# A change to a kernel

A Trainium2 kernel in raw Bass. Each change is traced through the code before it is run; then its result is given, and at the end why.

## The inputs

From the reference program:

~~~python
kernel_name = 'mk_prb_d2_jaxref_r8_a6a3e3'
~~~

The reference program's inputs, by name, type and shape:

~~~text
L0_attn_u: float32 [4, 256, 512]
L0_attn_Lambda_ri: float32 [64, 2]
L0_attn_p_ri: float32 [64, 2]
L0_attn_q_ri: float32 [64, 2]
L0_attn_Vc_ri: float32 [64, 64, 2]
L0_attn_Ct_ri: float32 [1, 64, 2]
L0_attn_Bp: float32 [64, 1]
L0_attn_D: float32 [1]
L0_attn_log_step: float32 [1]
L0_ffn_W_gate: float32 [1376, 512]
L0_ffn_W_up: float32 [1376, 512]
L0_ffn_W_down: float32 [512, 1376]
L1_attn_wq: float32 [512, 6144]
L1_attn_wkv: float32 [512, 8256]
L1_attn_wo: float32 [4096, 512]
L1_ffn_W_base: float32 [512, 512]
L1_ffn_b_base: float32 [512]
L1_ffn_W_gate: float32 [8, 512]
L1_ffn_W_thr: float32 [512]
L1_ffn_b_thr: float32 [1]
L1_ffn_A_w: float32 [8, 16, 512]
L1_ffn_B_w: float32 [8, 512, 16]
~~~

## The kernel

This version passes the check below. Parts that the changes do not touch are left out, as marked.

~~~python
from contextlib import ExitStack
import concourse.bass as bass
from concourse import mybir
P = 128
F32 = mybir.dt.float32
F32R = mybir.dt.float32r
ALU = mybir.AluOpType
ACT = mybir.ActivationFunctionType
AX_X = mybir.AxisListType.X
BATCH, SEQ, DM = 4, 256, 512
TOK = BATCH * SEQ
NT = TOK // P
KD = DM // P
HALF = TOK // 2
TH = NT // 2
FF = 1376
NF = (FF + P - 1) // P
# ... lines 18 to 25 left out
WC = DM + ER + NE + 2
CUT = 384
EPS = 1e-5
NEG = -1e30
MAX_THRESHOLD, SCALING = 0.125, 2.0
AHEAD = [("Q", 0, 0), ("K", 0, 0), ("V", 0), ("V", 1)]
# ... lines 32 to 36 left out
for _p, _unit in enumerate([("Q", 2, 0), ("K", 2, 0), ("Q", 2, 1), ("K", 2, 1),
                            ("Q", 3, 0), ("K", 3, 0), ("Q", 3, 1), ("K", 3, 1)], 5):
    START += [("S", _p), ("T", _p - 1), _unit, ("O", _p - 1)]
GROUP = START + [
    ("S", 13), ("T", 12), ("Q", 4, 0), ("O", 12),
    ("S", 14), ("T", 13), ("K", 4, 0), ("O", 13),
    ("S", 15), ("T", 14), ("V", 8), ("O", 14), ("W", 0), ("T", 15), ("V", 9), ("O", 15)] + [("W", t) for t in range(NT)][1:]
LAST_GROUP = START + [
    ("S", 13), ("T", 12), ("A", 0), ("O", 12),
    ("S", 14), ("T", 13), ("A", 1), ("A", 2), ("O", 13),
    ("S", 15), ("T", 14), ("A", 3), ("O", 14), ("A", 4), ("T", 15), ("A", 5), ("O", 15), ("A", 6), ("A", 7)] + [
    ("B", t) for t in range(NT)]
def units(steps):
# ... lines 50 to 55 stand in the diff
          ("N", 14), ("N", 15)]
LAST_SPLITS = [s for s in SPLITS if s[0] != "v" and s not in (("q", 4), ("k", 4))]
NQK = 2 * GH
NVO = GH + KD
RING = 2
def matmul3(nc, out, w_hi, w_lo, x_hi, x_lo, first, last):
    nc.tensor.matmul(out, w_hi, x_hi, start=first, stop=False)
    nc.tensor.matmul(out, w_hi, x_lo, start=False, stop=False)
    return nc.tensor.matmul(out, w_lo, x_hi, start=False, stop=last)
def as_f32(ap):
    return ap.bitcast(F32)
def layer0(nc, sem, shared, ins, ffn_sb, expert_sb, small_sb):
    acc, xT_hi, xT_lo, ident, ident_dram, banks, y_done = shared
    (x, w_gu, w_down, lam, p_ri, q_ri, ct, vc, bp, d_skip, log_step, om_rows, om_cols, tables,
     w_comb, b_base, b_thr, w_expb) = ins
    G, D = 0, 4
    (hT_hi, hT_lo, gu_stage, gu_hi, gu_lo, wd_stage, wd_hi, wd_lo, work, toep_hi, toep_lo, tab) = ffn_sb
    wc_hi, wc_lo, wb_hi, wb_lo, s4, hwT_hi, hwT_lo, uv_place = expert_sb
    uv = uv_place[:, 0:2 * KD * P].rearrange("p (a t j) -> p a t j", a=2, t=KD)
    vcs, bps, sm, ex, exi, bb, vv, omc, cs, A, dsk, st, mv, ln, gt = small_sb
    cos_t = tab[:, 0:KD * DM].rearrange("p (t l) -> p t l", t=KD)
    sin_t = tab[:, KD * DM:].rearrange("p (t l) -> p t l", t=KD)
    wc_stage = tab[:, 0:KD * WC].rearrange("p (k n) -> p k n", k=KD)
    wb_stage = tab[:, KD * WC:KD * WC + DM]
# ... lines 80 to 85 left out
    x_loaded = [sem(f"x_loaded{t}") for t in range(NT)]
# ... lines 87 to 91 left out
    wc_loaded = sem("wc_loaded")
    bias_loaded = sem("bias_loaded")
    gu_hi_done = sem("gu_hi_done")
    gu_ready = sem("gu_ready")
    gu_used = sem("gu_used")
# ... lines 97 to 100 left out
    h_lo_done = sem("h_lo_done")
    wd_hi_done = sem("wd_hi_done")
    wd_ready = sem("wd_ready")
    wd_used = sem("wd_used")
    var_done = sem("var_done")
    sd_done = sem("sd_done")
    xn_done = sem("xn_done")
    xT_done = sem("xT_done")
# ... lines 109 to 114 stand in the diff
    uv_done = sem("uv_done")
    toep_done = sem("toep_done")
    toep_copied = sem("toep_copied")
    toep_masked = sem("toep_masked")
    toep_ready = sem("toep_ready")
    x1_done = sem("x1_done")
    comb_hi_done = sem("comb_hi_done")
    comb_ready = sem("comb_ready")
    base_done = sem("base_done")
    hg_done = sem("hg_done")
    base_added = sem("base_added")
# ... lines 126 to 135 left out
    def ffn_tiles(eng, half, body, first=0, end=NF // 2 + 1):
        if first < min(end, NF // 2):
            with eng.Fori(first, min(end, NF // 2)) as it:
                for j in range(2):
                    n = half * NF + j
                    body(it * 2 + j, n % 2, it + n // 2)
        if end > NF // 2:
            n = half * NF + NF - 1
            body(NF - 1, n % 2, n // 2)
    def sync_program(sp):
        def load_x(t):
            sp.dma_start(acc[:, t, :], x[t * P:(t + 1) * P, :]).then_inc(x_loaded[t], 16)
        def load_gu(f, i, seen):
            sp.wait_ge(gu_ready, seen * 2 + i + 1)
# ... lines 150 to 153 left out
        ffn_tiles(sp, 0, load_gu, 0, 1)
        for t in range(TH, NT):
# ... lines 156 to 158 left out
        sp.dma_start(sm[:, 8:9], log_step.partition_broadcast(NS)).then_inc(s4_loaded, 16)
        sp.dma_start(vcs[:, :], vc).then_inc(s4_loaded, 16)
        sp.dma_start(bps[:, :], bp.partition_broadcast(NS)).then_inc(s4_loaded, 16)
        sp.dma_start(om, om_rows.partition_broadcast(NS)).then_inc(s4_loaded, 16)
        sp.dma_start(omc[:, :, :], om_cols).then_inc(s4_loaded, 16)
        sp.dma_start(dsk[:, 0:1], d_skip.partition_broadcast(P)).then_inc(s4_loaded, 16)
        sp.dma_start(bias, b_base.partition_broadcast(P)).then_inc(bias_loaded, 16)
        sp.dma_start(dsk[:, 1:2], b_thr.partition_broadcast(P)).then_inc(bias_loaded, 16)
        ffn_tiles(sp, 0, load_gu, 1, 2)
        sp.dma_start(tab[:, :], tables).then_inc(tab_loaded, 16)
        for half in range(2):
            ffn_tiles(sp, half, load_gu, 0 if half else 2)
            for c in range(NF):
                n = half * NF + c
                if n >= 2:
                    sp.wait_ge(wd_ready, n - 1)
                sp.dma_start(wd_stage[:, n % 2], w_down[c]).then_inc(wd_loaded[n % 2], 16)
        sp.wait_ge(toep_done, 1)
        sp.dma_start(wc_stage, w_comb.rearrange("k p n -> p k n")).then_inc(wc_loaded, 16)
        sp.dma_start(wb_stage, w_expb).then_inc(wc_loaded, 16)
        sp.wait_ge(comb_ready, KD + 1)
        sp.wait_ge(xT_done, 2 * NT)
    def gpsimd_program(pool):
        for half in range(2):
            def split_gu(f, i, seen):
                n = seen * 2 + i
                pool.wait_ge(gu_loaded[i], seen * 16 + 16)
                pool.wait_ge(gu_used, n + 1)
                pool.sem_inc(wait_passed, 1)
                nc.gpsimd.tensor_scalar(gu_hi[:, i], gu_stage[:, i], 1.0, 1.0, ALU.mult, ALU.mult).then_inc(gu_hi_done, 1)
# ... lines 189 to 195 stand in the diff
                pool.wait_ge(wd_loaded[i], 16 * (n // 2 + 1))
                if n >= 2:
                    pool.wait_ge(wd_used, n - 1)
                nc.gpsimd.tensor_scalar(wd_hi[:, i], wd_stage[:, i], 1.0, 1.0, ALU.mult, ALU.mult).then_inc(wd_hi_done, 1)
# ... lines 200 to 215 stand in the diff
        pool.wait_ge(bias_loaded, 32)
        for t in range(NT):
            pool.wait_ge(xn_done, NT + t + 1)
            nc.gpsimd.tensor_tensor(acc[:, t, :], acc[:, t, :], bias, ALU.add).then_inc(bias_added, 1)
# ... lines 220 to 228 stand in the diff
            nc.scalar.activation(xT_hi[:, :, t * P:(t + 1) * P],
                                 banks[:, bank, :].rearrange("p (k n) -> p k n", k=KD),
                                 ACT.Copy).then_inc(xT_hi_done, 1)
        def ffn(half):
            def silu_tile(f, i, seen):
                n = seen * 2 + i
                act.wait_ge(gu_used, n + 3)
                nc.scalar.activation(work[:, i], banks[:, G + 2 * i], ACT.Silu).then_inc(silu_done, 1)
                act.wait_ge(h_done, n + 3)
                nc.scalar.activation(hT_hi[:, f], work[:, 2 + i], ACT.Copy).then_inc(h_hi_done, 1)
            ffn_tiles(act, half, silu_tile)
        def hg_copy(tiles):
            for n in tiles:
# ... lines 242 to 245 left out
                nc.scalar.activation(hg[:, t, :], banks[:, G + 2 * (n % 2) + 1, DM - CUT:WC - CUT],
                                     ACT.Copy).then_inc(hg_done, 1)
        def gate_exps(half):
            act.wait_ge(ge_in, 2 * half + 2)
            nc.scalar.activation(ge, ge, ACT.Exp).then_inc(ge_done, 1)
            nc.scalar.activation(gt[:, 1, :], gt[:, 0, :], ACT.Exp, scale=-1.0).then_inc(ge_done, 1)
        def hwT_evac(half):
            for t in range(TH):
                n = half * TH + t
                act.wait_ge(hwT_done, n + 1)
# ... lines 256 to 284 stand in the diff
        def link(ins):
            chained[0] += 1
            ins.then_inc(dve_chain, 1)
            dve.wait_ge(dve_chain, chained[0])
        nc.vector.memset(gt[:, 8, :], 1.0).then_inc(ones_set, 1)
# ... lines 290 to 317 stand in the diff
            nc.vector.tensor_tensor(xT_lo[:, :, cols], banks[:, bank, :].rearrange("p (k n) -> p k n", k=KD),
                                    as_f32(xT_hi[:, :, cols]), ALU.subtract).then_inc(xT_lo_done, 1)
        def ffn(half, between):
            def h_tile(f, i, seen):
                n = seen * 2 + i
                dve.wait_ge(silu_done, n + 1)
                nc.vector.tensor_tensor(work[:, 2 + i], banks[:, G + 2 * i + 1], work[:, i],
                                        ALU.mult).then_inc(h_done, 1)
                dve.wait_ge(h_hi_done, n + 1)
                nc.vector.tensor_tensor(hT_lo[:, f], work[:, 2 + i], as_f32(hT_hi[:, f]),
                                        ALU.subtract).then_inc(h_lo_done, 1)
            cuts = [0, *sorted(between), NF // 2 + 1]
            for first, end in zip(cuts, cuts[1:]):
                if first in between:
                    between[first]()
                ffn_tiles(dve, half, h_tile, first, end)
        one_m, one_p, w_im, dr, di, sq = (s4[0:NS, i, :] for i in range(6))
        def step_size():
# ... lines 336 to 338 left out
            link(nc.vector.tensor_scalar(n, xx, 1.4426950408889634, 1.5 * 2 ** 23, ALU.mult, ALU.add))
            link(nc.vector.tensor_scalar(n, n, -1.5 * 2 ** 23, None, ALU.add))
            link(nc.vector.scalar_tensor_tensor(r, n, -0.693359375, xx, ALU.mult, ALU.add))
            link(nc.vector.scalar_tensor_tensor(r, n, 2.12194440e-4, r, ALU.mult, ALU.add))
            nc.vector.tensor_scalar(exi[:, :], n, 127.0, 2.0 ** 23, ALU.add, ALU.mult)
            link(nc.vector.tensor_scalar(poly, r, 1 / 5040, 1 / 720, ALU.mult, ALU.add))
            for coef in (1 / 120, 1 / 24, 1 / 6, 1 / 2, 1.0, 1.0):
                link(nc.vector.tensor_scalar(poly, poly, r, coef, ALU.mult, ALU.add))
            link(nc.vector.tensor_scalar(sm[:, 9:10], poly, as_f32(exi[:, :]), 2.0, ALU.mult, ALU.mult))
        def cauchy_d():
            link(nc.vector.tensor_scalar(sm[:, 11:12], sm[:, 0:1], -1.0, None, ALU.mult))
            nc.vector.tensor_scalar(bb[:, 4:5], sm[:, 1:2], -1.0, None, ALU.mult)
            link(nc.vector.tensor_tensor(sm[:, 10:11], sm[:, 11:12], sm[:, 9:10], ALU.subtract))
            link(nc.vector.tensor_scalar(dr, one_m, sm[:, 9:10], None, ALU.mult))
            link(nc.vector.scalar_tensor_tensor(dr, one_p, sm[:, 11:12], dr, ALU.mult, ALU.add))
            link(nc.vector.scalar_tensor_tensor(dr, w_im, sm[:, 1:2], dr, ALU.mult, ALU.add))
            link(nc.vector.tensor_scalar(di, w_im, sm[:, 10:11], None, ALU.mult))
            link(nc.vector.scalar_tensor_tensor(di, one_p, bb[:, 4:5], di, ALU.mult, ALU.add))
        def cauchy_inverse():
            link(nc.vector.tensor_tensor(sq, dr, dr, ALU.mult))
            link(nc.vector.tensor_tensor(one_m, di, di, ALU.mult))
            link(nc.vector.tensor_tensor(sq, sq, one_m, ALU.add))
            link(nc.vector.reciprocal(sq, sq))
            nc.vector.tensor_tensor(dr, dr, sq, ALU.mult)
            link(nc.vector.scalar_tensor_tensor(di, di, -1.0, sq, ALU.mult, ALU.mult))
        def cauchy_numerators():
            for c in range(2):
                link(nc.vector.tensor_tensor(sq[:, 0:NS], vcs[:, c * NS:(c + 1) * NS], bps[:, :], ALU.mult))
                link(nc.vector.tensor_reduce(bb[:, 2 * c:2 * c + 1], sq[:, 0:NS], AX_X, ALU.add))
            nc.vector.tensor_copy(bb[:, 1:2], sm[:, 2:3])
            link(nc.vector.tensor_copy(bb[:, 3:4], sm[:, 3:4]))
            for n, a in enumerate((6, 4)):
                re, im = sm[:, a:a + 1], sm[:, a + 1:a + 2]
                link(nc.vector.tensor_scalar(bb[:, 5:7], bb[:, 0:2], re, None, ALU.mult))
                link(nc.vector.scalar_tensor_tensor(vv[:, 2 * n:2 * n + 2], bb[:, 2:4], im, bb[:, 5:7],
                                                    ALU.mult, ALU.add))
                link(nc.vector.tensor_scalar(bb[:, 5:7], bb[:, 0:2], im, None, ALU.mult))
                link(nc.vector.scalar_tensor_tensor(vv[:, 4 + 2 * n:6 + 2 * n], bb[:, 2:4], re, bb[:, 5:7],
                                                    ALU.mult, ALU.subtract))
# ... lines 378 to 380 left out
        def roots():
            dve.wait_ge(cauchy_done, 1)
            nc.vector.tensor_copy(A[:, :, :], banks[:, D, 0:KD * 8].rearrange("p (t c) -> p t c",
# ... lines 384 to 390 left out
            def cmul(o, u, v, t):
# ... lines 392 to 395 left out
                nc.vector.tensor_tensor(c(o), c(t), c(t + 1), ALU.subtract)
                link(nc.vector.tensor_tensor(c(o + 1), c(t + 2), c(t + 3), ALU.add))
                return c(o), c(o + 1)
            den = cmul(0, (wr, wi), a(3), 8)
            link(nc.vector.tensor_scalar(c(0), c(0), 1.0, None, ALU.add))
# ... lines 401 to 404 left out
            link(nc.vector.tensor_tensor(c(8), c(8), c(9), ALU.add))
            link(nc.vector.reciprocal(c(8), c(8)))
# ... lines 407 to 409 left out
            nc.vector.tensor_tensor(c(8), a(0)[0], quo[0], ALU.subtract)
            link(nc.vector.tensor_tensor(c(9), a(0)[1], quo[1], ALU.subtract))
            link(nc.vector.tensor_scalar(cs[:, 8:10, :], cs[:, 8:10, :], 2.0 / DM, None, ALU.mult))
        def phases():
            dve.wait_ge(tab_loaded, 16)
            for t in range(KD):
# ... lines 416 to 418 left out
                nc.vector.scalar_tensor_tensor(uv[:, 0, t], sin_t[:, t, 0:P], im, s4[:, 6, 0:P], ALU.mult, ALU.add)
                link(nc.vector.scalar_tensor_tensor(uv[:, 1, t], sin_t[:, t, 0:P], re, s4[:, 6, P:2 * P],
                                                    ALU.mult, ALU.subtract))
            dve.sem_inc(uv_done, 1)
        def toeplitz():
            dve.wait_ge(toep_done, 1)
            nc.vector.tensor_copy(s4[:, 5, :], banks[:, G + 1, :]).then_inc(toep_copied, 1)
            dve.wait_ge(toep_masked, 1)
            nc.vector.tensor_copy(s4[:, 6, P:], s4[:, 5, P:])
            nc.vector.scalar_tensor_tensor(s4[:, 6, 0:P], ident[:, :], dsk[:, 0:1], s4[:, 5, 0:P],
                                           ALU.mult, ALU.add).then_inc(toep_ready, 1)
            dve.wait_ge(toep_ready, 2)
# ... lines 431 to 441 stand in the diff
            dve.wait_ge(bias_added, n + 1)
            nc.vector.tensor_tensor(acc[:, t, 0:CUT], acc[:, t, 0:CUT], banks[:, bank, 0:CUT], ALU.add)
            nc.vector.tensor_tensor(acc[:, t, CUT:DM], acc[:, t, CUT:DM], banks[:, bank + 1, 0:DM - CUT],
                                    ALU.add).then_inc(base_added, 1)
        def gates(half):
            dve.wait_ge(hg_done, half * TH + TH)
            logits = hg[:, :, ER:ER + NE]
# ... lines 449 to 451 left out
            nc.vector.tensor_tensor(ge, logits, wide(2), ALU.subtract).then_inc(ge_in, 1)
            nc.vector.tensor_scalar(gt[:, 0, :], hg[:, :, ER + NE], dsk[:, 1:2], None, ALU.add).then_inc(ge_in, 1)
            dve.wait_ge(ge_done, 2 * half + 2)
            nc.vector.tensor_reduce(gt[:, 3, :], ge, AX_X, ALU.add)
            link(nc.vector.tensor_scalar(gt[:, 4, :], gt[:, 1, :], 1.0, None, ALU.add))
            nc.vector.reciprocal(gt[:, 5, :], gt[:, 3, :])
            link(nc.vector.reciprocal(gt[:, 6, :], gt[:, 4, :]))
            nc.vector.tensor_tensor(gw, ge, wide(5), ALU.mult)
            link(nc.vector.tensor_scalar(gt[:, 6, :], gt[:, 6, :], MAX_THRESHOLD, None, ALU.mult))
            link(nc.vector.tensor_tensor(gw, gw, wide(6), ALU.subtract))
            link(nc.vector.tensor_scalar(gw, gw, 0.0, None, ALU.max))
            link(nc.vector.tensor_reduce(gt[:, 7, :], gw, AX_X, ALU.add))
            link(nc.vector.tensor_scalar(gt[:, 8, :], gt[:, 7, :], 0.0, None, ALU.is_equal))
            link(nc.vector.tensor_tensor(gt[:, 7, :], gt[:, 7, :], gt[:, 8, :], ALU.add))
            link(nc.vector.reciprocal(gt[:, 9, :], gt[:, 7, :]))
# ... lines 467 to 475 left out
        def experts_add(half):
            for t in range(TH):
                n = half * TH + t
                dve.wait_ge(hwT_hi_done, n + 1)
                nc.vector.tensor_tensor(hwT_lo[:, t % 2], banks[:, D + t % 2, 0:P],
                                        as_f32(hwT_hi[:, t % 2]), ALU.subtract).then_inc(hwT_lo_done, 1)
                if t:
                    expert_out(n - 1)
            expert_out(half * TH + TH - 1)
        def expert_out(n):
# ... lines 486 to 507 stand in the diff
            xT_evac(NT + t, D + t - TH)
        for n in range(2, TH):
            linear_add(n)
# ... lines 511 to 519 stand in the diff
            pe.wait_ge(xn_done, n + 1)
            for k in range(KD):
                ins = nc.tensor.transpose(banks[:, bank, k * P:(k + 1) * P],
                                          work[:, n % TH, k * P:(k + 1) * P], ident[:, :])
            ins.then_inc(xT_done, 1)
        def gate_up(half):
            def tile(f, i, seen):
                n = seen * 2 + i
                pe.wait_ge(gu_ready, n + 3)
                pe.wait_ge(h_done, n + 1)
                for m in range(2):
                    for k in range(KD):
                        cols = slice(half * HALF, (half + 1) * HALF)
                        ins = matmul3(nc, banks[:, G + 2 * i + m], gu_hi[:, i, m, k], gu_lo[:, i, m, k],
                                      xT_hi[:, k, cols], xT_lo[:, k, cols], k == 0, k == KD - 1)
                ins.then_inc(gu_used, 1)
            return tile
        def down(half, chunks):
            for c in chunks:
                n = half * NF + c
                pe.wait_ge(wd_ready, n + 1)
                pe.wait_ge(h_lo_done, n + 1)
                for t in range(TH):
                    cols = slice(t * P, (t + 1) * P)
                    ins = matmul3(nc, banks[:, D + t], hT_hi[:, c, cols], hT_lo[:, c, cols],
                                  wd_hi[:, n % 2], wd_lo[:, n % 2], c == 0, False)
                ins.then_inc(wd_used, 1)
        def convolve(half):
            pe.wait_ge(toep_ready, 3)
            for t in range(half * TH, half * TH + TH):
                cols = slice(t * P, (t + 1) * P)
                for j in range(KD):
                    lo = min(j * P, DM - 2 * P)
                    src = slice(P + lo - j * P, P + DM - j * P)
                    ins = matmul3(nc, banks[:, D + t % TH, lo:DM], xT_hi[:, j, cols], xT_lo[:, j, cols],
                                  toep_hi[:, src], toep_lo[:, src], False, j == KD - 1)
                ins.then_inc(y_done, 1)
        def linear(n):
            cols = slice(n * P, (n + 1) * P)
            bank = G + 2 * (n % 2)
            pe.wait_ge(comb_ready, KD)
            pe.wait_ge(xT_lo_done, NT + max(n + 1, TH))
            if n >= 2:
                pe.wait_ge(base_added, n - 1)
            for b, part in ((bank, slice(0, CUT)), (bank + 1, slice(CUT, WC))):
                for k in range(KD):
                    ins = matmul3(nc, banks[:, b, 0:part.stop - part.start], xT_hi[:, k, cols], xT_lo[:, k, cols],
                                  wc_hi[:, k, part], wc_lo[:, k, part], k == 0, k == KD - 1)
            ins.then_inc(base_done, 1)
        def experts(half):
            for t in range(TH + 1):
                n = half * TH + t
                if t < TH:
# ... lines 573 to 575 left out
                    nc.tensor.transpose(banks[:, D + t % 2, 0:P], hw[:, t, :], ident[:, :]).then_inc(hwT_done, 1)
                if t:
                    expert_product(n - 1)
        def expert_product(n):
            i = n % 2
            pe.wait_ge(hwT_lo_done, n + 1)
            pe.wait_ge(comb_ready, KD + 1)
            if n >= 2:
# ... lines 584 to 594 stand in the diff
            nc.tensor.matmul(out, s4[0:NS, 3, t * P:(t + 1) * P], vv[:, 0:8], start=True, stop=False)
            ins = nc.tensor.matmul(out, s4[0:NS, 4, t * P:(t + 1) * P], vv[:, 8:16], start=False, stop=True)
# ... lines 597 to 605 stand in the diff
            for t in range(KD):
# ... lines 607 to 613 stand in the diff
        down(1, range(0, 6))
        for t in range(TH):
            transposes(NT + t, G + t)
        down(1, range(6, NF))
        convolve(1)
        for n in range(2):
            linear(n)
        pe.wait_ge(x1_done, NT)
        for t in range(TH, NT):
# ... lines 623 to 631 stand in the diff
    acc, xT_hi, xT_lo, ident, ident_dram, banks, y_done = shared
    w_qk, w_v, w_o, mask_dram, out = ins
    oT_hi, oT_lo, wo_hi, wo_lo = late_sb
    (qT_hi, qT_lo, kT_hi, kT_lo, v_hi, v_lo, q_full, k_full, v_full, p_full, wqk_stage, wvo_stage, wqk_hi, wqk_lo,
     wv_hi, wv_lo, prob, pT_hi, pT_lo, mask, top, total, inv) = attention_sb
    G, S, T, O = 0, 4, 6, 7
    mask_loaded = sem("mask_loaded")
    qk_loaded = [sem(f"qk_loaded{i}") for i in range(RING)]
# ... lines 640 to 661 left out
    NA = len(AHEAD)
    JV = KD
    def is_split(step):
        return step[0] in "QK" or step[0] == "V" and step[1] % 2 == 0
# ... lines 666 to 668 left out
    def split_unit(steps, step):
        return len(list(filter(is_split, AHEAD))) + list(filter(is_split, units(steps))).index(step) + 1
    def vo_piece(kind, n):
        return JV + n + GH * (kind == "v")
    def unit_bank(n):
        return banks[:, G + (n - 1) % GBANKS]
# ... lines 675 to 678 left out
    def unit_parts(step, bank):
# ... lines 680 to 682 left out
        two = slice(2 * step[2], 2 * step[2] + 2)
        tiles = bank.rearrange("p (b r n) -> p b r n", b=2, r=2)
        if step[0] == "Q":
            return (tiles[:, :, 1], qT_hi[:, two], qT_lo[:, two]), (tiles[:, :, 0], q_full[:, two])
        cols = slice(step[2] * HALF, (step[2] + 1) * HALF)
        return (bank, kT_hi[:, cols], kT_lo[:, cols]), (tiles[:, :, 0], k_full[:, two])
    def row_tiles(p):
        yield 0, prob[:, p % 2, 0:P], banks[:, S + p % 2, 0:P], mask[:, P:2 * P]
        yield 1, prob[:, p % 2, P:3 * P], banks[:, S + p % 2, 2 * P:4 * P], mask[:, :]
    def sync_program(sp):
        sp.wait_ge(credit_given, 1)
        sp.wait_ge(y_done, NT)
# ... lines 695 to 709 left out
        for t in range(NT):
            sp.wait_ge(unit_free, (NG - 1) * NU + unit(LAST_GROUP, ("B", t)) + FREE0)
            sp.dma_start(out[t * P:(t + 1) * P, :], acc[:, t, :]).then_inc(out_done, 16)
        sp.wait_ge(out_done, 16 * NT)
    def gpsimd_program(pool):
        def split(src, hi, lo, count, ready):
            nc.gpsimd.tensor_scalar(hi, src, 1.0, 1.0, ALU.mult, ALU.mult).then_inc(split_hi, 1)
            pool.wait_ge(split_hi, count)
            nc.gpsimd.tensor_tensor(lo, src, as_f32(hi), ALU.subtract).then_inc(ready, 1)
# ... lines 719 to 724 left out
        def group(g, splits):
            pieces = 2 + KD
            for kind, n in splits:
                if kind == "N":
# ... lines 729 to 731 left out
                    nc.gpsimd.tensor_scalar(prob[:, i, 0:P], prob[:, i, 0:P], inv[:, i, 0:1], 1.0,
                                            ALU.mult, ALU.mult)
                    nc.gpsimd.tensor_scalar(prob[:, i, P:3 * P], prob[:, i, P:3 * P], inv[:, i, 1:2], 1.0,
# ... lines 735 to 749 left out
    def unit_evac_hi(act, n, g, step):
        (src, hi, _), whole = unit_parts(step, unit_bank(n))
        act.wait_ge(unit_done, g * NU + n)
        if whole:
            nc.scalar.activation(whole[1], whole[0], ACT.Copy)
        nc.scalar.activation(hi, src, ACT.Copy).then_inc(unit_hi, 1)
    def unit_evac_lo(dve, n, split_n, g, step):
        (src, hi, lo), _ = unit_parts(step, unit_bank(n))
        dve.wait_ge(unit_hi, g * n_split_units + split_n)
        nc.vector.tensor_tensor(lo, src, as_f32(hi), ALU.subtract).then_inc(unit_free, 1)
# ... lines 760 to 777 stand in the diff
                project(pe, n, 0, step)
    def scalar_program(act):
        def exps(g, p):
            act.wait_ge(s_top, g * PAIRS + p + 1)
            for r, pr, _, _ in row_tiles(p):
                ins = nc.scalar.activation(pr, pr, ACT.Exp, bias=top[:, p % 2, r:r + 1], scale=-1.0,
                                           accum_out=total[:, p % 2, r:r + 1])
            ins.then_inc(exp_done, 1)
        def group(g, steps):
            for step in steps:
# ... lines 788 to 791 left out
                elif step[0] == "T":
                    p = step[1]
                    act.wait_ge(t_done, g * PAIRS + p + 1)
                    nc.scalar.activation(p_full[:, p % 2], banks[:, T, 2 * P:3 * P], ACT.Copy)
                    nc.scalar.activation(pT_hi[:, p % 2], banks[:, T, 0:2 * P], ACT.Copy).then_inc(pT_hi_done, 1)
                    if p + 1 < PAIRS:
                        exps(g, p + 1)
                elif step[0] == "O" and step[1] % 2:
                    h, half = step[1] // BATCH, step[1] % BATCH // 2
                    act.wait_ge(o_done, g * PAIRS + step[1] + 1)
                    nc.scalar.activation(oT_hi[:, h, half * HALF:(half + 1) * HALF], banks[:, O],
                                         ACT.Copy).then_inc(oT_hi_done, 1)
        groups(act, group, GROUP, LAST_GROUP)
    def vector_program(dve):
        def inverse(g, p):
            dve.wait_ge(exp_done, g * PAIRS + p + 1)
            nc.vector.reciprocal(inv[:, p % 2, :], total[:, p % 2, :]).then_inc(inv_done, 1)
        def group(g, steps):
            for step in steps:
                if step[0] == "S":
# ... lines 812 to 814 left out
                    for r, pr, sc, ma in row_tiles(p):
                        ins = nc.vector.tensor_tensor_reduce(out=pr, in0=sc, in1=ma, scale=-QK_SCALE, scalar=3e38,
                                                             op0=ALU.add, op1=ALU.min,
# ... lines 818 to 825 left out
                elif step[0] in "WAB":
                    t, n = step[1], unit(steps, step)
                    dve.wait_ge(unit_done, g * NU + n)
                    nc.vector.tensor_tensor(acc[:, t, :], acc[:, t, :], unit_bank(n), ALU.add).then_inc(unit_free, 1)
                elif step[0] == "T":
                    p = step[1]
                    dve.wait_ge(pT_hi_done, g * PAIRS + p + 1)
                    nc.vector.tensor_tensor(pT_lo[:, p % 2], banks[:, T, 0:2 * P],
                                            as_f32(pT_hi[:, p % 2]), ALU.subtract).then_inc(pT_ready, 1)
                    if p + 1 < PAIRS:
                        inverse(g, p + 1)
                elif step[0] == "O" and step[1] % 2:
                    h, half = step[1] // BATCH, step[1] % BATCH // 2
                    cols = slice(half * HALF, (half + 1) * HALF)
                    dve.wait_ge(oT_hi_done, g * (PAIRS // 2) + step[1] // 2 + 1)
                    nc.vector.tensor_tensor(oT_lo[:, h, cols], banks[:, O], as_f32(oT_hi[:, h, cols]),
                                            ALU.subtract).then_inc(oT_ready, 1)
        dve.wait_ge(mask_loaded, 16)
        groups(dve, group, GROUP, LAST_GROUP)
    def project(pe, n, g, step):
        kind, h, half = step
        m, cols = "QK".index(kind), slice(half * HALF, (half + 1) * HALF)
        pe.wait_ge(unit_free, g * NU + n - GBANKS + FREE0)
        pe.wait_ge(qk_ready, g * NQK + 2 * h + m + 1 + QK0)
        for k in range(KD):
            ins = matmul3(nc, unit_bank(n), wqk_hi[:, h % RING, m, k], wqk_lo[:, h % RING, m, k],
                          xT_hi[:, k, cols], xT_lo[:, k, cols], k == 0, k == KD - 1)
        ins.then_inc(unit_done, 1)
    def values_or_output(pe, u, g, step):
        kind, n = step
        cols = slice(n % NT * P, (n % NT + 1) * P)
        pe.wait_ge(unit_free, g * NU + u - GBANKS + FREE0)
        heads = range(GH)
        if kind == "V":
            if n in (0, 1, NT, NT + 1):
                pe.wait_ge(vo_ready, g * NVO + (vo_piece("v", KD - 1) + 1 if n >= NT else KD) + VO0)
            left, right = (xT_hi, xT_lo), (wv_hi, wv_lo)
# ... lines 863 to 867 left out
        for k in heads:
            ins = matmul3(nc, unit_bank(u), left[0][:, k, cols], left[1][:, k, cols],
                          right[0][:, k], right[1][:, k], k == heads.start, k == heads.stop - 1)
        ins.then_inc(unit_done, 1)
    def tensor_program(pe):
        def group(g, steps):
            for step in steps:
# ... lines 875 to 879 left out
                elif kind == "S":
# ... lines 881 to 884 left out
                    keys = slice(b * SEQ, (b + 1) * SEQ)
                    nc.tensor.matmul(banks[:, S + n % 2, 0:P], q_full[:, b], k_full[:, b], start=True, stop=True)
                    ins = matmul3(nc, banks[:, S + n % 2, 2 * P:4 * P], qT_hi[:, b], qT_lo[:, b],
                                  kT_hi[:, keys], kT_lo[:, keys], True, True)
                    ins.then_inc(s_done, 1)
                elif kind == "T":
                    pe.wait_ge(norm_done, g * PAIRS + n + 1)
                    for block in range(3):
                        part = slice(block * P, (block + 1) * P)
                        ins = nc.tensor.transpose(banks[:, T, part], prob[:, n % 2, part], ident[:, :])
                    ins.then_inc(t_done, 1)
                elif kind == "O":
# ... lines 897 to 902 left out
                    cols = slice(b % 2 * SEQ, (b % 2 + 1) * SEQ)
                    d = slice(h * DH, (h + 1) * DH)
                    matmul3(nc, banks[:, O, cols], v_hi[:, b, d], v_lo[:, b, d], pT_hi[:, n % 2], pT_lo[:, n % 2],
                            True, False)
                    ins = nc.tensor.matmul(banks[:, O, cols.start + P:cols.stop], v_full[:, b, d], p_full[:, n % 2],
# ... lines 908 to 917 left out
    return (sync_program, gpsimd_program, scalar_program, vector_program, tensor_program,
            scalar_ahead, vector_ahead, tensor_ahead, credits)
def build(nc, x, w_gu, w_down, lam, p_ri, q_ri, ct, vc, bp, d_skip, log_step, om_rows, om_cols, tables,
          w_comb, b_base, b_thr, w_expb, w_qk, w_v, w_o, identity, mask, out):
    with ExitStack() as ctx:
        def place(stack, *tensors):
            return [stack.enter_context(nc.sbuf_tensor(name, shape, dt)) for name, shape, dt in tensors]
        def split(name, shape):
            return (f"{name}_hi", shape, F32R), (f"{name}_lo", shape, F32R)
        def sem(name):
            return ctx.enter_context(nc.semaphore(name))
        acc, xT_hi, xT_lo, ident = place(ctx, ("acc", [P, NT, DM], F32), *split("xT", [P, KD, TOK]),
                                         ("ident", [P, P], F32))
        small_sb = place(ctx, ("vcs", [NS, 2 * NS], F32), ("bps", [NS, NS], F32), ("sm", [NS, 12], F32),
                         ("ex", [NS, 4], F32), ("exi", [NS, 1], mybir.dt.int32), ("bb", [NS, 8], F32),
                         ("vv", [NS, 16], F32), ("omc", [P, 2, KD], F32), ("cs", [P, 12, KD], F32),
                         ("A", [P, KD, 8], F32), ("dsk", [P, 2], F32), ("st", [P, TH, 6], F32),
                         ("mv", [P, TH, 2], F32), ("ln", [P, 4, TH], F32), ("gt", [P, 10, TH], F32))
# ... lines 936 to 941 left out
        with ExitStack() as early:
            ffn_sb = place(early, *split("hT", [P, NF, HALF]), ("gu_stage", [P, 2, 2, KD, P], F32),
# ... lines 944 to 946 left out
        attention_sb = place(ctx, *split("qT", [P, BATCH, P]), *split("kT", [P, TOK]),
# ... lines 948 to 954 left out
                             ("top", [P, 2, 2], F32), ("total", [P, 2, 2], F32), ("inv", [P, 2, 2], F32))
        banks = ctx.enter_context(nc.psum_tensor("banks", [P, 8, DM], F32))
        shared = (acc, xT_hi, xT_lo, ident, identity, banks, sem("y_done"))
        (sync_0, gpsimd_0, scalar_0, vector_0, tensor_0) = layer0(
            nc, sem, shared, (x, w_gu, w_down, lam, p_ri, q_ri, ct, vc, bp, d_skip, log_step, om_rows, om_cols,
                              tables, w_comb, b_base, b_thr, w_expb), ffn_sb, expert_sb, small_sb)
        (sync_1, gpsimd_1, scalar_1, vector_1, tensor_1, scalar_ahead, vector_ahead, tensor_ahead,
         credits) = attention(nc, sem, shared, (w_qk, w_v, w_o, mask, out), late_sb, attention_sb)
        block = ctx.enter_context(nc.Block())
        @block.sync
        def _(sp):
            sync_0(sp)
            sync_1(sp)
        @block.gpsimd
        def _(pool):
            gpsimd_0(pool)
# ... lines 971 to 986 stand in the diff
    f = np.arange(DM)
    w = np.exp(-2j * np.pi * f / DM)
    om_rows = np.stack([1 - w.real, 1 + w.real, w.imag]).astype(np.float32)
    om_cols = np.stack([1 + w.real, w.imag]).astype(np.float32).reshape(2, KD, P).transpose(2, 0, 1)
    turn = 2 * np.pi * (f[:, None] * f[None, :] % DM) / DM
    tables = np.stack([np.cos(turn), np.sin(turn)]).astype(np.float32)
    tables = tables.reshape(2, KD, P, DM).transpose(2, 0, 1, 3).reshape(P, 2 * KD * DM)
# ... lines 994 to 997 left out
def layout(a):
# ... lines 999 to 1001 left out
    pad = ((0, 0), (0, NF * P - FF))
    gate, up, down = (np.pad(w, pad) for w in (a["L0_ffn_W_gate"].T, a["L0_ffn_W_up"].T, a["L0_ffn_W_down"]))
# ... lines 1004 to 1007 left out
    return {
        "x": a["L0_attn_u"].reshape(TOK, DM),
        "w_gu": np.stack([chunks(gate, NF), chunks(up, NF)], axis=2),
        "w_down": down.T.reshape(NF, P, DM),
# ... lines 1012 to 1014 left out
        "w_comb": comb.T.reshape(KD, P, WC), "b_base": a["L1_ffn_b_base"], "b_thr": a["L1_ffn_b_thr"],
        "w_expb": a["L1_ffn_B_w"].transpose(0, 2, 1).reshape(ER, DM),
# ... lines 1017 to 1020 left out
ORDER = ["x", "w_gu", "w_down", "lam", "p_ri", "q_ri", "ct", "vc", "bp", "d_skip", "log_step", "om_rows", "om_cols",
         "tables", "w_comb", "b_base", "b_thr", "w_expb", "w_qk", "w_v", "w_o", "identity", "mask"]
# ... lines 1023 to 1036 left out
~~~

## The check

Each version is built for the chip and then run in the instruction-level simulator with its race detector on. The run must end, and the outputs must be finite and agree with the reference within bounds. A version can fail by a data race, a semaphore race, a deadlock, NaN or inf, wrong values, a read of memory that it has not written, or a refusal by the build. The simulator fills memory that was never written with NaN and refuses most reads of bytes that still belong to an earlier tile.

## Change 1, to the kernel above

~~~diff
--- before.py
+++ after.py
@@ -50,6 +50,7 @@
     return [s for s in steps if s[0] in "QKVWAB"]
 NU = len(units(GROUP))
 GBANKS = 4
+WARM_UP = 11
 SPLITS = [("q", 1), ("k", 1), ("N", 0), ("o", 0), ("N", 1), ("q", 2), ("N", 2), ("k", 2), ("N", 3), ("o", 1),
           ("N", 4), ("o", 2), ("N", 5), ("q", 3), ("N", 6), ("k", 3), ("N", 7), ("o", 3), ("N", 8), ("v", 0),
           ("N", 9), ("v", 1), ("N", 10), ("q", 4), ("N", 11), ("v", 2), ("N", 12), ("k", 4), ("N", 13), ("v", 3),
@@ -109,6 +110,7 @@
     xT_hi_done = sem("xT_hi_done")
     xT_lo_done = sem("xT_lo_done")
     ones_set = sem("ones_set")
+    zeros_set = sem("zeros_set")
     cauchy_in = sem("cauchy_in")
     cauchy_done = sem("cauchy_done")
     cauchy_read = sem("cauchy_read")
@@ -189,7 +191,18 @@
                 pool.wait_ge(gu_hi_done, n + 1)
                 nc.gpsimd.tensor_tensor(gu_lo[:, i], gu_stage[:, i], as_f32(gu_hi[:, i]),
                                         ALU.subtract).then_inc(gu_ready, 1)
-            ffn_tiles(pool, half, split_gu)
+            if half:
+                ffn_tiles(pool, half, split_gu, 0, 2)
+                pool.wait_ge(wc_loaded, 32)
+                for k in range(KD):
+                    nc.gpsimd.tensor_scalar(wc_hi[:, k], wc_stage[:, k], 1.0, 1.0,
+                                            ALU.mult, ALU.mult).then_inc(comb_hi_done, 1)
+                    pool.wait_ge(comb_hi_done, k + 1)
+                    nc.gpsimd.tensor_tensor(wc_lo[:, k], wc_stage[:, k], as_f32(wc_hi[:, k]),
+                                            ALU.subtract).then_inc(comb_ready, 1)
+                    ffn_tiles(pool, half, split_gu, 2 + k, 3 + k)
+            else:
+                ffn_tiles(pool, half, split_gu)
             for c in range(NF):
                 n = half * NF + c
                 i = n % 2
@@ -200,16 +213,10 @@
                 pool.wait_ge(wd_hi_done, n + 1)
                 nc.gpsimd.tensor_tensor(wd_lo[:, i], wd_stage[:, i], as_f32(wd_hi[:, i]),
                                         ALU.subtract).then_inc(wd_ready, 1)
-                if n == 7:
+                if n == 9:
                     pool.wait_ge(toep_copied, 1)
                     nc.gpsimd.affine_select(out=s4[:, 5, 0:P], in_=s4[:, 5, 0:P], compare_op=ALU.is_ge, fill=0.0,
                                             base=0, pattern=[[1, P]], channel_multiplier=-1).then_inc(toep_masked, 1)
-        pool.wait_ge(wc_loaded, 32)
-        for k in range(KD):
-            nc.gpsimd.tensor_scalar(wc_hi[:, k], wc_stage[:, k], 1.0, 1.0, ALU.mult, ALU.mult).then_inc(comb_hi_done, 1)
-            pool.wait_ge(comb_hi_done, k + 1)
-            nc.gpsimd.tensor_tensor(wc_lo[:, k], wc_stage[:, k], as_f32(wc_hi[:, k]),
-                                    ALU.subtract).then_inc(comb_ready, 1)
         nc.gpsimd.tensor_scalar(wb_hi[:, :], wb_stage, 1.0, 1.0, ALU.mult, ALU.mult).then_inc(comb_hi_done, 1)
         pool.wait_ge(comb_hi_done, KD + 1)
         nc.gpsimd.tensor_tensor(wb_lo[:, :], wb_stage, as_f32(wb_hi[:, :]), ALU.subtract).then_inc(comb_ready, 1)
@@ -220,9 +227,9 @@
     def scalar_program(act, ahead):
         act.wait_ge(ones_set, 1)
         nc.scalar.activation(gt[:, 9, :], gt[:, 8, :], ACT.Sqrt)
-        def sqrt_var(n):
+        def sqrt_var(n, js=slice(0, TH)):
             act.wait_ge(var_done, n + 1)
-            nc.scalar.activation(ln[:, 1, :], ln[:, 0, :], ACT.Sqrt).then_inc(sd_done, 1)
+            nc.scalar.activation(ln[:, 1, js], ln[:, 0, js], ACT.Sqrt).then_inc(sd_done, 1)
         def xT_evac(n, bank):
             act.wait_ge(xT_done, n + 1)
             t = n % NT
@@ -256,29 +263,31 @@
                 if n >= 2:
                     act.wait_ge(moe_done, n - 1)
                 nc.scalar.activation(hwT_hi[:, t % 2], banks[:, D + t % 2, 0:P], ACT.Copy).then_inc(hwT_hi_done, 1)
-        sqrt_var(0)
+        sqrt_var(0, slice(0, 2))
+        sqrt_var(1, slice(2, TH))
         for t in range(TH):
             xT_evac(t, D + t)
         ffn(0)
-        sqrt_var(1)
+        sqrt_var(2)
         for t in range(TH, NT):
             xT_evac(t, G + t - TH)
         act.wait_ge(toep_ready, 1)
         nc.scalar.activation(toep_hi[:, P:], s4[:, 6, :], ACT.Copy).then_inc(toep_ready, 1)
         ffn(1)
-        sqrt_var(2)
+        sqrt_var(3)
         for t in range(TH):
             xT_evac(NT + t, G + t)
-        sqrt_var(3)
+        sqrt_var(4)
         hg_copy(range(0, 2))
         for t in range(TH, NT):
             xT_evac(NT + t, D + t - TH)
         hg_copy(range(2, TH))
         gate_exps(0)
         hg_copy(range(TH, NT))
+        ahead(0, 2)
         hwT_evac(0)
         gate_exps(1)
-        ahead()
+        ahead(2, 4)
         hwT_evac(1)
     def vector_program(dve, ahead):
         chained = [0]
@@ -290,28 +299,38 @@
         dve.sem_inc(h_done, 2)
         dve.sem_inc(gu_ready, 2)
         dve.sem_inc(gu_used, 2)
+        nc.vector.memset(as_f32(toep_lo[:, 0:P]), 0.0).then_inc(zeros_set, 1)
         nc.vector.memset(as_f32(toep_hi[:, 0:P]), 0.0)
-        link(nc.vector.memset(as_f32(toep_lo[:, 0:P]), 0.0))
-        def norm(n, half):
-            tiles = range(half * TH, half * TH + TH)
-            for j, t in enumerate(tiles):
-                if n < 2:
-                    dve.wait_ge(x_loaded[t], 16)
-                ins = nc.vector.bn_stats(st[:, j, :], acc[:, t, :])
+        def stats(t):
+            return nc.vector.bn_stats(st[:, t % TH, :], acc[:, t, :])
+        def variance(tiles):
+            for t in tiles:
+                ins = nc.vector.bn_aggr(mv[:, t % TH, :], st[:, t % TH, :])
             link(ins)
-            for j in range(TH):
-                ins = nc.vector.bn_aggr(mv[:, j, :], st[:, j, :])
-            link(ins)
-            nc.vector.tensor_scalar(ln[:, 0, :], mv[:, :, 1], EPS, None, ALU.add).then_inc(var_done, 1)
+            js = slice(tiles[0] % TH, tiles[-1] % TH + 1)
+            nc.vector.tensor_scalar(ln[:, 0, js], mv[:, js, 1], EPS, None, ALU.add).then_inc(var_done, 1)
+        def inverse_deviation(n, tiles):
             dve.wait_ge(sd_done, n + 1)
-            link(nc.vector.reciprocal(ln[:, 2, :], ln[:, 1, :]))
-            link(nc.vector.tensor_tensor(ln[:, 3, :], ln[:, 2, :], ln[:, 2, :], ALU.mult))
-            link(nc.vector.tensor_tensor(ln[:, 3, :], ln[:, 3, :], ln[:, 0, :], ALU.mult))
-            link(nc.vector.tensor_scalar(ln[:, 3, :], ln[:, 3, :], -0.5, 1.5, ALU.mult, ALU.add))
-            link(nc.vector.tensor_tensor(ln[:, 2, :], ln[:, 2, :], ln[:, 3, :], ALU.mult))
-            for j, t in enumerate(tiles):
+            v, sd, inv, y = (ln[:, i, tiles[0] % TH:tiles[-1] % TH + 1] for i in range(4))
+            link(nc.vector.reciprocal(inv, sd))
+            link(nc.vector.tensor_tensor(y, inv, inv, ALU.mult))
+            link(nc.vector.tensor_tensor(y, y, v, ALU.mult))
+            link(nc.vector.tensor_scalar(y, y, -0.5, 1.5, ALU.mult, ALU.add))
+            link(nc.vector.tensor_tensor(inv, inv, y, ALU.mult))
+        def normalise(tiles):
+            for t in tiles:
+                j = t % TH
                 nc.vector.tensor_scalar(work[:, j], acc[:, t, :], mv[:, j, 0:1], ln[:, 2, j:j + 1],
                                         ALU.subtract, ALU.mult).then_inc(xn_done, 1)
+        def norm(n, tiles):
+            variance(tiles)
+            inverse_deviation(n, tiles)
+            normalise(tiles)
+        def load_stats(tiles):
+            for t in tiles:
+                dve.wait_ge(x_loaded[t], 16)
+                ins = stats(t)
+            link(ins)
         def xT_evac(n, bank):
             dve.wait_ge(xT_hi_done, n + 1)
             cols = slice((n % NT) * P, (n % NT + 1) * P)
@@ -431,11 +450,18 @@
             nc.vector.tensor_tensor(toep_lo[:, P:], s4[:, 6, :], as_f32(toep_hi[:, P:]),
                                     ALU.subtract).then_inc(toep_ready, 1)
         def residual(half):
-            for t in range(half * TH, half * TH + TH):
-                dve.wait_ge(y_done, t + 1)
-                ins = nc.vector.tensor_tensor(acc[:, t, :], acc[:, t, :], banks[:, D + t % TH, :], ALU.add)
-                ins.then_inc(x1_done, 1)
-            dve.wait_ge(x1_done, half * TH + TH)
+            for t in range(half * TH, half * TH + TH + half):
+                if t < half * TH + TH:
+                    dve.wait_ge(y_done, t + 1)
+                    nc.vector.tensor_tensor(acc[:, t, :], acc[:, t, :], banks[:, D + t % TH, :],
+                                            ALU.add).then_inc(x1_done, 1)
+                if half and t > TH:
+                    dve.wait_ge(x1_done, t)
+                    ins = stats(t - 1)
+            if half:
+                link(ins)
+            else:
+                dve.wait_ge(x1_done, TH)
         def linear_add(n):
             t, bank = n, G + 2 * (n % 2)
             dve.wait_ge(hg_done, n + 1)
@@ -486,22 +512,36 @@
             dve.wait_ge(moe_done, n + 1)
             nc.vector.tensor_tensor(acc[:, n, :], acc[:, n, :], banks[:, D + 2 + n % 2, :],
                                     ALU.add).then_inc(moe_added, 1)
-        norm(0, 0)
-        for t in range(TH):
+        first, second = range(0, 2), range(2, TH)
+        load_stats(first)
+        variance(first)
+        load_stats(second)
+        inverse_deviation(0, first)
+        normalise(first)
+        variance(second)
+        inverse_deviation(1, second)
+        normalise(second[:1])
+        xT_evac(0, D)
+        normalise(second[1:])
+        for t in range(1, TH):
             xT_evac(t, D + t)
         ffn(0, {1: step_size, 2: cauchy_d, 3: cauchy_inverse, 4: cauchy_numerators, 5: roots})
         phases()
-        norm(1, 1)
+        load_stats(range(TH, NT))
+        norm(2, range(TH, NT))
         for t in range(TH, NT):
             xT_evac(t, G + t - TH)
         toeplitz()
         residual(0)
         ffn(1, {})
-        norm(2, 0)
+        for t in range(TH):
+            ins = stats(t)
+        link(ins)
+        norm(3, range(TH))
         for t in range(TH):
             xT_evac(NT + t, G + t)
         residual(1)
-        norm(3, 1)
+        norm(4, range(TH, NT))
         for n in range(2):
             linear_add(n)
         for t in range(TH, NT):
@@ -511,9 +551,10 @@
         gates(0)
         for n in range(TH, NT):
             linear_add(n)
+        ahead(0, 2)
         experts_add(0)
         gates(1)
-        ahead()
+        ahead(2, 4)
         experts_add(1)
     def tensor_program(pe, ahead):
         def transposes(n, bank):
@@ -584,11 +625,23 @@
                 pe.wait_ge(moe_added, n - 1)
             matmul3(nc, banks[:, D + 2 + i], hwT_hi[:, i], hwT_lo[:, i], wb_hi[:, :], wb_lo[:, :],
                     True, True).then_inc(moe_done, 1)
+        pe.wait_ge(zeros_set, 1)
+        for _ in range(WARM_UP):
+            nc.tensor.matmul(banks[:, G, 0:P], as_f32(toep_lo[:, 0:P]), as_f32(toep_lo[:, 0:P]), start=True, stop=True)
         pe.wait_ge(ident_loaded, 16)
         for t in range(TH):
             transposes(t, D + t)
-        pe.wait_ge(xT_lo_done, TH)
-        ffn_tiles(pe, 0, gate_up(0), 0, 5)
+        pe.wait_ge(gu_ready, 3)
+        for part in range(2):
+            cols = slice(part * (HALF // 2), (part + 1) * (HALF // 2))
+            pe.wait_ge(xT_lo_done, (part + 1) * TH // 2)
+            for m in range(2):
+                for k in range(KD):
+                    ins = matmul3(nc, banks[:, G + m, cols], gu_hi[:, 0, m, k], gu_lo[:, 0, m, k],
+                                  xT_hi[:, k, cols], xT_lo[:, k, cols], k == 0, k == KD - 1)
+        ins.then_inc(gu_used, 1)
+        gate_up(0)(1, 1, 0)
+        ffn_tiles(pe, 0, gate_up(0), 1, 5)
         pe.wait_ge(cauchy_in, 1)
         for t in range(KD):
             out = banks[:, D, 8 * t:8 * t + 8]
@@ -597,9 +650,10 @@
         ins.then_inc(cauchy_done, 1)
         ffn_tiles(pe, 0, gate_up(0), 5, 6)
         pe.wait_ge(cauchy_read, 1)
-        down(0, range(0, 4))
+        down(0, range(0, 6))
         for t in range(TH, NT):
             transposes(t, G + t - TH)
+        down(0, range(6, 8))
         pe.wait_ge(xT_lo_done, NT)
         pe.wait_ge(uv_done, 1)
         for i, table in enumerate((cos_t, sin_t)):
@@ -607,7 +661,7 @@
                 ins = nc.tensor.matmul(banks[:, G + 1, :], uv[:, i, t], table[:, t, :],
                                        start=i + t == 0, stop=i * KD + t == 2 * KD - 1)
         ins.then_inc(toep_done, 1)
-        down(0, range(4, NF))
+        down(0, range(8, NF))
         convolve(0)
         ffn_tiles(pe, 1, gate_up(1), 0, 6)
         pe.wait_ge(x1_done, TH)
@@ -623,9 +677,11 @@
             transposes(NT + t, D + t - TH)
         for n in range(2, NT):
             linear(n)
+        pe.wait_ge(base_added, NT - 1)
+        ahead(0, 2)
         experts(0)
         pe.wait_ge(base_added, NT)
-        ahead()
+        ahead(2, 4)
         experts(1)
     return sync_program, gpsimd_program, scalar_program, vector_program, tensor_program
 def attention(nc, sem, shared, ins, late_sb, attention_sb):
@@ -760,18 +816,18 @@
     def v_evac(dve, n, g, step):
         dve.wait_ge(unit_done, g * NU + n)
         nc.vector.tensor_copy(v_full[:, step[1] // 2 % BATCH], unit_bank(n)).then_inc(unit_free, 1)
-    def scalar_ahead(act):
-        for n, step in enumerate(AHEAD, 1):
+    def scalar_ahead(act, start, stop):
+        for n, step in enumerate(AHEAD[start:stop], start + 1):
             if is_split(step):
                 unit_evac_hi(act, n, 0, step)
-    def vector_ahead(dve):
-        for n, step in enumerate(AHEAD, 1):
+    def vector_ahead(dve, start, stop):
+        for n, step in enumerate(AHEAD[start:stop], start + 1):
             if is_split(step):
                 unit_evac_lo(dve, n, n, 0, step)
             else:
                 v_evac(dve, n, 0, step)
-    def tensor_ahead(pe):
-        for n, step in enumerate(AHEAD, 1):
+    def tensor_ahead(pe, start, stop):
+        for n, step in enumerate(AHEAD[start:stop], start + 1):
             if step[0] == "V":
                 values_or_output(pe, n, 0, step)
             else:
@@ -971,16 +1027,16 @@
             gpsimd_1(pool)
         @block.scalar
         def _(act):
-            scalar_0(act, lambda: scalar_ahead(act))
+            scalar_0(act, lambda *part: scalar_ahead(act, *part))
             scalar_1(act)
         @block.vector
         def _(dve):
             credits(dve)
-            vector_0(dve, lambda: vector_ahead(dve))
+            vector_0(dve, lambda *part: vector_ahead(dve, *part))
             vector_1(dve)
         @block.tensor
         def _(pe):
-            tensor_0(pe, lambda: tensor_ahead(pe))
+            tensor_0(pe, lambda *part: tensor_ahead(pe, *part))
             tensor_1(pe)
 def constants():
     import numpy as np
~~~

### Trace

1. Hunks in order.
 - Constant `WARM_UP = 11`; semaphore `zeros_set`.
 - GpSimd half 1: `wc_hi`/`wc_lo` split moved between gate/up splits, with `wc_loaded`, `comb_hi_done`, `comb_ready`, `gu_ready`.
 - GpSimd mask step from `n == 7` to `n == 9` (`toep_copied`, `toep_masked`, `s4[:, 5]`); old `wc` block removed.
 - ScalarE: `sqrt_var` takes a slice, five calls instead of four; `ahead` split in two.
 - VectorE: memset of `toep_lo` now increments `zeros_set`; `norm` cut into `stats`, `variance`, `inverse_deviation`, `normalise` (`st`, `mv`, `ln`, `work`, `var_done`, `sd_done`, `xn_done`).
 - VectorE `residual` takes statistics in half 1 (`x1_done`, `st`); new call order; `ahead` split.
 - TensorE: warm-up matmuls into bank G; tile 0 of gate/up in two column halves; `down(0, ...)` cuts moved; `ahead(0, 2)` after `base_added` 7.
 - Attention `*_ahead` functions take `start, stop`; lambdas pass them.

2. Warm-up. `nc.vector.memset(as_f32(toep_lo[:, 0:P]), 0.0).then_inc(zeros_set, 1)` writes the bytes and `pe.wait_ge(zeros_set, 1)` precedes the reads. Output is 128 fp32 columns of bank 0, within one bank. No other engine reads bank 0 before the gate product, whose `k == 0` matmul starts again. Do the memsets need the removed `link`? `toep_hi` and `toep_lo` are next used by `convolve` after `toep_ready` reaches 3, far later on the same VectorE queue, which the Trainium skill's PSUM page calls strict FIFO. Operands are fp32 in SBUF, output PSUM: legal. Closed.

3. Tile 0 in halves. For part 0, columns 0:256 of banks 0 and 1 finish all k before part 1 starts. Does part 1's `k == 0` start damage part 0? The Trainium skill's PSUM page says such a start clears bits over the bank, not data, and part 0 receives no further accumulation. `xT_lo_done` 2 covers tiles 0 and 1 (columns 0:256), 4 covers the rest. `gu_ready` 3 is tile 0's usual `n + 3`; `h_done` 1 is already in the credit of 2. `gu_used` goes to 3, then `gate_up(0)(1, 1, 0)` is n = 1, then the loop from 1 to 5 gives n = 2..9. Counts agree.

4. Norm counts. `var_done` goes 1, 2 (first, second pair), 3, 4, 5; ScalarE waits n + 1 for n = 0..4, and VectorE waits `sd_done` 1..5. Slices are 0:2 and 2:4, then 0:4. `ln[:, 0, js]` is read by VectorE only after `sd_done`, which follows `var_done`. Could `xT_evac(0, D)` before `normalise(second[1:])` block? It needs `xT_hi_done` 1, which needs `xT_done` 1, hence `xn_done` 1, and ScalarE has passed `sqrt_var(1)` because `variance(second)` came first. No cycle. `xn_done` ends the four phases at 4, 8, 12, 16, as the bias wait `NT + t + 1` expects.

5. `residual(1)`. t = 4 adds tile 4, `x1_done` 5. t = 5 waits `y_done` 6, adds tile 5, waits `x1_done` 5, takes stats of tile 4. t = 8 only waits 8 and takes stats of tile 7, then `link(ins)`. Reading `acc` before the bias add is safe: GpSimd waits for `xn_done` NT + t + 1, after the later normalise. Closed.

6. GpSimd mask at n = 9. Its chunk 9 needs `wd_used` 8, which `down(0, range(0, 6))` and `down(0, range(6, 8))` supply before `toep_done`. VectorE then copies and increments `toep_copied`; TensorE's next `down(0, range(8, NF))` needs `wd_ready` 9, 10, 11, where the last comes after the mask. VectorE needs `toep_masked`, and TensorE does not wait for `toep_ready` until `convolve(0)`. Closed.

7. GpSimd half 1, the moved `wc` block. NF = (1376 + 127) // 128 = 11, NF // 2 = 5. `ffn_tiles(pool, 1, split_gu, 0, 2)` runs it = 0, 1 with j = 0, 1: global n = 11, 12, 13, 14. Fifteen tiles are then split, so `gu_ready` = 2 + 15 = 17. The next instruction is `pool.wait_ge(wc_loaded, 32)`.
 Who increments `wc_loaded`? The two transfers `sp.dma_start(wc_stage, ...)` and `sp.dma_start(wb_stage, w_expb)`, 16 each, together exactly 32. They stand at the end of the sync program, outside `for half in range(2)`, and no hunk touches that program.

8. Can the sync queue reach those transfers while GpSimd stands there? In half 1 it first runs `ffn_tiles(sp, half, load_gu, 0 ...)`. `load_gu` begins with `sp.wait_ge(gu_ready, seen * 2 + i + 1)`, that is n + 1.
 - n = 11: waits 12, met once tile 9 is split.
 - n = 14: waits 15, met.
 - n = 16: waits 17, met by the value from step 7.
 - n = 17: waits 18. That needs the split of tile 15, which is `ffn_tiles(pool, half, split_gu, 2, 3)`, issued after the `wc_loaded` wait.
 The sync queue stops at n = 17 with n = 17..21 and the eleven half-1 `w_down` loads still ahead of `wc_loaded`. Those `w_down` loads would block too, since n = 13 onwards waits for `wd_ready` 12 or more, given by half-1 splits that GpSimd does after the gate/up tiles.

9. Could another increment raise `wc_loaded` or `gu_ready`? `gu_ready` has the VectorE credit of 2 and the one increment per `split_gu`. For `wc_loaded`, the left-out lines inside `load_gu` and in the early sync part cannot be read, but `wc_stage` is a view of `tab`, which holds the cosine and sine tables until `toep_done`, and the printed pair already supplies the full 32. The cycle is: GpSimd waits for `wc_loaded` 32; sync must pass `gu_ready` 18 first; only GpSimd raises `gu_ready`. It holds on every schedule. TensorE then starves at `gu_ready` for n = 15 (18), followed by ScalarE and VectorE.

10. Remaining places. `ahead(0, 2)` on TensorE writes banks 0 and 1 (n = 1, 2); `base_added` 7 covers linear tile 6, the last user of those banks, while tile 7 sits in banks 2 and 3. `enumerate(AHEAD[start:stop], start + 1)` keeps the unit numbers 1..4, and the first two, Q and K, are both split units with indexes 1, 2. The lambdas pass both arguments. ScalarE and VectorE place `ahead(0, 2)` before the experts of half 0, as TensorE does. No fault there.

11. Weighing. The new PSUM halves, the statistics and the warm-up all close. The moved `wc` split waits on a transfer that the sync program issues only after all of half 1's gate/up and down loads, and those need the same GpSimd queue to go on. Expected: the run stops in half 1 with sync at `gu_ready` 18 and GpSimd at `wc_loaded` 32, a certain deadlock that no other fault precedes.

Verdict before the run: it deadlocks (chance of passing: 3 in 100).

### Result

The version deadlocked.

~~~text
DeadlockException: Deadlock detected!
simulate(): machine quiescent with 9 timeline(s) still parked — deadlock:
  Core 0: SP waits for PL, PL waits for SP.
  The program has branches, so an instruction said to be still to come may never run.
  Core 0: SP is stuck at I-5399 (FusedRegOps, just before kernel.py:152): gu_ready (Sem119) is 17 and must be >= 18. PL I-506 (TensorTensor, kernel.py:192) would add 1, but comes 6 instructions after I-493, where PL is stuck; 6 more instructions would add to it.
  Core 0: PL is stuck at I-493 (TensorScalarPtr, kernel.py:198): wc_loaded (Sem116) is 0 and must be >= 32. SP I-203 (DMACopy, kernel.py:179) would add 16, but comes 19 instructions after I-5399, where SP is stuck; 1 more instruction would add to it.
  Core 0: ACT is stuck at I-1074 (Activation, kernel.py:243): gu_used (Sem120) is 17 and must be >= 18. PE I-3271 (Matmult, kernel.py:65) adds 1 on each pass of its loop, and PE is stuck in that loop at I-3246; 2 more instructions would add to it.
  Core 0: DVE is stuck at I-1969 (TensorTensor, kernel.py:343): silu_done (Sem122) is 15 and must be >= 16. ACT I-1074 (Activation, kernel.py:243) adds 1 on each pass of its loop, and ACT is stuck in that loop at I-1074; 2 more instructions would add to it.
  Core 0: PE is stuck at I-3246 (RegisterAlu
~~~

## Trying a fix

Steps 7 to 9 found this cycle: PL at I-493 has `wc_loaded` 0 of 32, SP at I-5399 has `gu_ready` 17 of 18. Both `wc_loaded` transfers must precede tile 15's load, still after `toep_done`; issuing them there keeps the moved split.

~~~diff
--- before.py
+++ after.py
@@ -170,5 +170,10 @@
         sp.dma_start(tab[:, :], tables).then_inc(tab_loaded, 16)
         for half in range(2):
-            ffn_tiles(sp, half, load_gu, 0 if half else 2)
+            if half:
+                ffn_tiles(sp, half, load_gu, 0, 2)
+                sp.wait_ge(toep_done, 1)
+                sp.dma_start(wc_stage, w_comb.rearrange("k p n -> p k n")).then_inc(wc_loaded, 16)
+                sp.dma_start(wb_stage, w_expb).then_inc(wc_loaded, 16)
+            ffn_tiles(sp, half, load_gu, 2)
             for c in range(NF):
                 n = half * NF + c
@@ -176,7 +181,4 @@
                     sp.wait_ge(wd_ready, n - 1)
                 sp.dma_start(wd_stage[:, n % 2], w_down[c]).then_inc(wd_loaded[n % 2], 16)
-        sp.wait_ge(toep_done, 1)
-        sp.dma_start(wc_stage, w_comb.rearrange("k p n -> p k n")).then_inc(wc_loaded, 16)
-        sp.dma_start(wb_stage, w_expb).then_inc(wc_loaded, 16)
         sp.wait_ge(comb_ready, KD + 1)
         sp.wait_ge(xT_done, 2 * NT)
~~~

Sync loads tiles 11 to 14; the last needs `gu_ready` 15, which GpSimd reaches before waiting for `wc_loaded`. `toep_done` needs no half-1 load, so 32 arrives, and it still protects the tables in `tab`. Tiles 15 to 21 follow in order. The remaining risk lies in what the deadlock hid: the early `ahead(0, 2)`, the late statistics, and left-out buffer views. The printed counts close, so passing is likely. Chance of passing: 86 in 100.

The patched version passed the check.

The pass confirms that the cycle is gone, though it proves no hunk alone, and the patched version was not run on a chip. The patch cures the fault and keeps the early split. "must precede tile 15's load" is too strict: tiles 15 and 16 wait for `gu_ready` 16 and 17, both met, so the transfers could also follow tile 16's load. The moved `toep_done` wait gives up no overlap: tile 13's load already needs splits that follow `toep_copied`.

## Why change 1 failed

The deciding rule comes from the code and the message: each queue runs its waits in program order. Before the change, GpSimd's `wc_loaded` wait followed every gate/up and down split, so sync could finish its loads first. The Trainium skill's page on debugging hangs names an unsatisfiable set of semaphore waits as a cause, so a chip would hang too (not run).

The trace in hindsight. The trace's verdict was right, and by the real cause. Steps 7 and 8 decided it, and their counts hold. So does step 9's `n = 15 (18)` for TensorE: ScalarE's wait in the message is for n = 15 as well.

Step 2 has one false phrase: "`toep_hi` and `toep_lo` are next used by `convolve`". The warm-up matmuls read `toep_lo[:, 0:P]` first, as the same step says earlier; its closing still holds.

Step 9 left open whether unseen lines raise `wc_loaded`. The message settles this: nothing had raised it, and only the two sync transfers would. The patched version's pass also bears out that no second fault stood behind the deadlock.

To carry over. When a block that waits for a DMA moves earlier on one engine's queue, find where the issuing queue starts that DMA, and check that every wait ahead of it can be met without work the moved wait now holds back.
